# Start-up memsets on the Pool queue of a raw cross-attention kernel, and how they are ordered

A Trainium2 kernel in raw Bass, reviewed for correctness before it was run.

## The reference

~~~python
import numpy as np
import jax
import jax.numpy as jnp
def _softmax(x, axis=-1):
    return jax.nn.softmax(x, axis=axis)
def _gelu(x):
    return jax.nn.gelu(x, approximate=True)
def _silu(x):
    return jax.nn.silu(x)
def _sigmoid(x):
    return jax.nn.sigmoid(x)
def _layernorm(x, axis=-1, eps=1e-05):
    m = jnp.mean(x, axis=axis, keepdims=True)
    v = jnp.var(x, axis=axis, keepdims=True)
    return (x - m) / jnp.sqrt(v + eps)
def _scatter_add(tgt, idx, src, axis=0):
    return tgt.at[idx].add(src)
def _segment_sum(src, seg, n):
    return jax.ops.segment_sum(src, seg, n)
kernel_name = 'mk_xattn_seq_d1_seqx_r4_00811d'
def setup_inputs(seed: int=0):
    np.random.seed(seed)
    _w = jnp.asarray
    def _rec_inputs():
        import jax
        import jax.numpy as jnp
        _rk = jax.random.key(seed)
        x = 7.22e-05 + 1 * jax.random.normal(jax.random.fold_in(_rk, 1), (4, 512, 256), jnp.float32)
        _lenS = 512 - jax.random.randint(jax.random.fold_in(_rk, 7), (4,), 0, max(1, 512 // 4) + 1, jnp.int32)
        _lenS2 = 512 - jax.random.randint(jax.random.fold_in(_rk, 8), (4,), 0, max(1, 512 // 4) + 1, jnp.int32)
        _ctx_1024P = jax.random.normal(jax.random.fold_in(_rk, 11), (4, 16, 256), jnp.float32)
        _ctx_1024c = jax.random.dirichlet(jax.random.fold_in(_rk, 511), 0.3 * jnp.ones((16,), jnp.float32), (4, 512))
        _ctx_1024t = jnp.einsum('bsk,bkd->bsd', _ctx_1024c, _ctx_1024P)
        _ctx_1024t = _ctx_1024t * jax.lax.rsqrt(jnp.mean(jnp.square(_ctx_1024t)) + 1e-12) * 0.953939
        ctx_1024 = 4.13588e-05 + 0.999923 * (_ctx_1024t + 0.3 * jax.random.normal(jax.random.fold_in(_rk, 611), (4, 512, 256), jnp.float32))
        return (x, ctx_1024)
    x, ctx_1024 = _rec_inputs()
    def _L0_xattn_setup():
        import jax, jax.numpy as jnp
        import numpy as np
        H_S = 256
        N_HEADS = 16
        P_S = H_S // N_HEADS
        LN_EPS = 1e-05
        def layer_norm(x, gamma, beta):
            mu = jnp.mean(x, axis=-1, keepdims=True)
            var = jnp.var(x, axis=-1, keepdims=True)
            return (x - mu) * jax.lax.rsqrt(var + LN_EPS) * gamma + beta
        def _split_heads(x):
            b, s, _ = x.shape
            return x.reshape(b, s, N_HEADS, P_S).transpose(0, 2, 1, 3)
        key = jax.random.key(seed)
        ks = jax.random.split(key, 8)
        scale = 1.0 / np.sqrt(H_S)
        B, S = (4, 512)
        return {'q': jax.random.normal(ks[0], (B, S, H_S), jnp.float32), 'k': jax.random.normal(ks[1], (B, S, H_S), jnp.float32), 'v': jax.random.normal(ks[2], (B, S, H_S), jnp.float32), 'ln_q_g': jnp.ones((H_S,), jnp.float32), 'ln_q_b': jnp.zeros((H_S,), jnp.float32), 'ln_k_g': jnp.ones((H_S,), jnp.float32), 'ln_k_b': jnp.zeros((H_S,), jnp.float32), 'ln_v_g': jnp.ones((H_S,), jnp.float32), 'ln_v_b': jnp.zeros((H_S,), jnp.float32), 'w_q': jax.random.normal(ks[3], (H_S, H_S), jnp.float32) * scale, 'w_k': jax.random.normal(ks[4], (H_S, H_S), jnp.float32) * scale, 'w_v': jax.random.normal(ks[5], (H_S, H_S), jnp.float32) * scale, 'w_fc': jax.random.normal(ks[6], (H_S, H_S), jnp.float32) * scale, 'b_fc': jnp.zeros((H_S,), jnp.float32)}
    _L0_xattn_all = _L0_xattn_setup()
    _L0_xattn_in = {k: v for k, v in _L0_xattn_all.items() if k in ('ln_q_g', 'ln_q_b', 'ln_k_g', 'ln_k_b', 'ln_v_g', 'ln_v_b', 'w_q', 'w_k', 'w_v', 'w_fc', 'b_fc')}
    del _L0_xattn_all
    return {'x': x, 'ctx_1024': ctx_1024, 'L0_xattn_ln_q_g': _L0_xattn_in['ln_q_g'], 'L0_xattn_ln_q_b': _L0_xattn_in['ln_q_b'], 'L0_xattn_ln_k_g': _L0_xattn_in['ln_k_g'], 'L0_xattn_ln_k_b': _L0_xattn_in['ln_k_b'], 'L0_xattn_ln_v_g': _L0_xattn_in['ln_v_g'], 'L0_xattn_ln_v_b': _L0_xattn_in['ln_v_b'], 'L0_xattn_w_q': _L0_xattn_in['w_q'], 'L0_xattn_w_k': _L0_xattn_in['w_k'], 'L0_xattn_w_v': _L0_xattn_in['w_v'], 'L0_xattn_w_fc': _L0_xattn_in['w_fc'], 'L0_xattn_b_fc': _L0_xattn_in['b_fc']}
def reference(x, ctx_1024, L0_xattn_ln_q_g, L0_xattn_ln_q_b, L0_xattn_ln_k_g, L0_xattn_ln_k_b, L0_xattn_ln_v_g, L0_xattn_ln_v_b, L0_xattn_w_q, L0_xattn_w_k, L0_xattn_w_v, L0_xattn_w_fc, L0_xattn_b_fc):
    import jax
    import jax.numpy as jnp
    def _L0_xattn_ref(q, k, v, ln_q_g, ln_q_b, ln_k_g, ln_k_b, ln_v_g, ln_v_b, w_q, w_k, w_v, w_fc, b_fc):
        import jax, jax.numpy as jnp
        import numpy as np
        H_S = 256
        N_HEADS = 16
        P_S = H_S // N_HEADS
        LN_EPS = 1e-05
        def layer_norm(x, gamma, beta):
            mu = jnp.mean(x, axis=-1, keepdims=True)
            var = jnp.var(x, axis=-1, keepdims=True)
            return (x - mu) * jax.lax.rsqrt(var + LN_EPS) * gamma + beta
        def _split_heads(x):
            b, s, _ = x.shape
            return x.reshape(b, s, N_HEADS, P_S).transpose(0, 2, 1, 3)
        b, q_l, _ = q.shape
        qh = _split_heads(layer_norm(q, ln_q_g, ln_q_b) @ w_q.T)
        kh = _split_heads(layer_norm(k, ln_k_g, ln_k_b) @ w_k.T)
        vh = _split_heads(layer_norm(v, ln_v_g, ln_v_b) @ w_v.T)
        scores = jnp.einsum('bhqp,bhkp->bhqk', qh, kh) / jnp.sqrt(jnp.float32(P_S))
        attn = jax.nn.softmax(scores, axis=-1)
        ctx = jnp.einsum('bhqk,bhkp->bhqp', attn, vh)
        ctx = ctx.transpose(0, 2, 1, 3).reshape(b, q_l, H_S)
        out = ctx @ w_fc.T + b_fc
        return q + out
    x = _L0_xattn_ref(x, ctx_1024, ctx_1024, L0_xattn_ln_q_g, L0_xattn_ln_q_b, L0_xattn_ln_k_g, L0_xattn_ln_k_b, L0_xattn_ln_v_g, L0_xattn_ln_v_b, L0_xattn_w_q, L0_xattn_w_k, L0_xattn_w_v, L0_xattn_w_fc, L0_xattn_b_fc)
    return x
_drawn_inputs = setup_inputs
def setup_inputs(seed=0):
    import zlib
    import numpy as np
    out = dict(_drawn_inputs(seed))
    spreads = {'L0_xattn_ln_q_g': (1.0, 0.2),
     'L0_xattn_ln_q_b': (0.0, 0.525),
     'L0_xattn_ln_k_g': (1.0, 0.2),
     'L0_xattn_ln_k_b': (0.0, 0.8),
     'L0_xattn_ln_v_g': (1.0, 0.2),
     'L0_xattn_ln_v_b': (0.0, 0.1),
     'L0_xattn_b_fc': (0.0, 0.1)}
    factors = {}
    for name, (base, spread) in spreads.items():
        noise = np.random.default_rng([zlib.crc32(name.encode()), seed]).standard_normal(out[name].shape)
        drawn = base * np.exp(spread * noise) if base else spread * noise
        out[name] = jnp.asarray(drawn.astype(out[name].dtype))
    for name, factor in factors.items():
        out[name] = (out[name] * factor).astype(out[name].dtype)
    return out
~~~

## The kernel before

This version failed with a data race:

~~~text
RaceCondition: Serialization hazard (Pool instruction with Q7 core 0 writing SBUF partitions 96-111 then Pool instruction with Q7 core 6 writing SBUF partitions 96-111): the earlier instruction is Pool instruction #5 and engine Pool is only synchronized with Pool instructions through #4 when the current instruction issues; two Q7 cores both reading, or both writing, the same 16 SBUF partitions at the same time can corrupt data and hang the Pool engine (seen on trn2 hardware). Make the Pool engine wait for the earlier instruction's completion before it issues the current one.
Earlier instruction:
I-643 :  PL Memset out=[dt.bfloat16@ks_set+786432:[[8192, 32], [1, 8192]]] mode=Const constant=16256  update:S[s_ones]++1
Current instruction:
I-644 :  PL Memset out=[dt.float32@v_st_set+16:[[2048, 128], [32, 64], [1, 16]]] mode=Const constant=1065353216  update:S[s_vones]++1
~~~

~~~python
from contextlib import ExitStack
import concourse.bass as bass
from concourse import mybir
F32 = mybir.dt.float32
BF16 = mybir.dt.bfloat16
ALU = mybir.AluOpType
ACT = mybir.ActivationFunctionType
AX = mybir.AxisListType
P = 128
B, S, DM = 4, 512, 256
HEADS, HD = 16, 16
G = 4
UNITS = HEADS // G
T = S // P
FT = DM // P
ROWS = 6 * HD
MROWS = 3
TILES = T * G
LEAD = 24
EPS = 1e-5
SCALE = float(HD) ** -0.5
QPARTS = ((0, 0, 3), (3, 1, 2), (5, 2, 1))
DMA = 16
def build(nc, x, ctx_in, wq, wk, wv, wfc, ln_cols, b_fc, eye, out):
    with ExitStack() as stack:
        def sb(name, shape, dt=F32):
            return stack.enter_context(nc.sbuf_tensor(name, shape, dt))
        def sem(name):
            return stack.enter_context(nc.semaphore(name))
        q_rows = nc.dram_tensor("q_rows", (B, 2, 6, HD, HEADS // 2, S), BF16, kind="Internal").ap()
        k_rows = nc.dram_tensor("k_rows", (B, 2, 6, HD, HEADS // 2, S), BF16, kind="Internal").ap()
        unit_out = nc.dram_tensor("unit_out", (B, UNITS, G, 32, S), F32, kind="Internal").ap()
        recip_rows = nc.dram_tensor("recip_rows", (B, HEADS, S), F32, kind="Internal").ap()
        ident = sb("ident", [P, P])
        ident_b = sb("ident_b", [P, P], BF16)
        w_sb = {n: sb("w_" + n, [P, FT, DM]) for n in ("q", "k", "v", "fc")}
        lnc = sb("lnc", [P, 6, FT])
        bias = sb("bias", [P, DM])
        eps = sb("eps", [P, 1])
        xin = sb("xin", [P, B * T, DM])
        cin = sb("cin", [P, B * T, DM])
        xn = sb("xn", [P, 2, T, DM])
        stats = sb("stats", [P, 2 * T, 6])
        mv = sb("mv", [P, 2 * T, 2])
        std = sb("std", [P, 2 * T])
        newton = sb("newton", [P, 4, 2 * T])
        rstd = sb("rstd", [P, 2 * T])
        lnT = sb("lnT", [P, 3, FT, S])
        parts = sb("parts", [P, 4, 3, S], BF16)
        rest = sb("rest", [P, 2, S])
        v_all = sb("v_all", [P, B * T, DM])
        qs = sb("qs", [P, UNITS, G, S], BF16)
        ks = sb("ks", [P, UNITS, G, S], BF16)
        neg_max = sb("neg_max", [P, 4, G, T])
        m_rest = sb("m_rest", [P, 2, G * T])
        m_parts = sb("m_parts", [P, 2, MROWS, G * T], BF16)
        m_rows = sb("m_rows", [MROWS * G * T, 2, P], BF16)
        v_st = sb("v_st", [P, UNITS, T, G, 32])
        zeros = sb("zeros", [P, T * G * HD])
        probs = sb("probs", [P, 4, G, S])
        o_sb = sb("o_sb", [P, 2, S])
        heads_out = cin[:, :, :].rearrange("p a b -> p (a b)").rearrange("p (h t) -> p h t", h=2)
        sums = sb("sums", [P, B, S // 8])
        recips = sb("recips", [P, B, S // 8])
        r_all = sb("r_all", [P, 2, B * S])
        ctxT = sb("ctxT", [P, 2, 2, S])
        ps = stack.enter_context(nc.psum_tensor("ps", [P, 8, S], F32))
        trn = [ps[:, k] for k in range(4)]
        prj = [ps[:, 4 + k] for k in range(2)]
        vps = [ps[:, 6 + k] for k in range(2)]
        st_ps = [ps[:, k] for k in range(2)]
        mx_ps = [ps[:, 2 + 2 * k:4 + 2 * k] for k in range(2)]
        pv_ps = ps[:, 6]
        mt_ps = ps[:, 7, 0:P // 2].bitcast(BF16)
        s_lx, s_lc, s_cst, s_w = sem("s_lx"), sem("s_lc"), sem("s_cst"), sem("s_w")
        s_ib, s_eps = sem("s_ib"), sem("s_eps")
        s_bs, s_mv, s_sd, s_nw, s_xn = sem("s_bs"), sem("s_mv"), sem("s_sd"), sem("s_nw"), sem("s_xn")
        s_tr, s_tev, s_prj, s_vprj, s_vev = sem("s_tr"), sem("s_tev"), sem("s_prj"), sem("s_vprj"), sem("s_vev")
        s_p1, s_rest, s_p2, s_p3, s_xr = sem("s_p1"), sem("s_rest"), sem("s_p2"), sem("s_p3"), sem("s_xr")
        s_pw = [sem(f"s_pw{k}") for k in range(4)]
        s_load = [sem(f"s_load{g}") for g in range(UNITS)]
        s_mrow = [sem(f"s_mrow{g}") for g in range(UNITS)]
        s_ones, s_vones = sem("s_ones"), sem("s_vones")
        s_mx, s_red, s_mstep, s_mp, s_mt, s_mtev = (sem("s_mx"), sem("s_red"), sem("s_mstep"), sem("s_mp"),
                                                    sem("s_mt"), sem("s_mtev"))
        s_st, s_exp, s_vst, s_pv, s_oev = sem("s_st"), sem("s_exp"), sem("s_vst"), sem("s_pv"), sem("s_oev")
        s_ow = [sem(f"s_ow{k}") for k in range(2)]
        s_ds, s_rc, s_rw, s_rr = sem("s_ds"), sem("s_rc"), sem("s_rw"), sem("s_rr")
        s_ct, s_fc, s_fin, s_out = sem("s_ct"), sem("s_fc"), sem("s_fin"), sem("s_out")
        x_t = x.rearrange("b (t p) d -> b p t d", p=P)
        c_t = ctx_in.rearrange("b (t p) d -> b p t d", p=P)
        out_t = out.rearrange("b (t p) d -> b p t d", p=P)
        s_zero = sem("s_zero")
        s_own = {e: sem("s_own_" + e) for e in ("sp", "dve", "pe")}
        def wait_alone(eng, name, semaphore, value):
            eng.wait_ge(semaphore, value)
            eng.sem_inc(s_own[name], 1)
        block = stack.enter_context(nc.Block())
        @block.sync
        def _(sp):
            def load_inputs(b):
                sp.dma_start(xin[:, bass.ts(b, T)], x_t[b]).then_inc(s_lx, DMA)
                sp.dma_start(cin[:, bass.ts(b, T)], c_t[b]).then_inc(s_lc, DMA)
            def write_parts(b):
                for k in range(4):
                    wait_alone(sp, "sp", s_p3, 4 * b + k + 1)
                    if k < 2:
                        for row, part, n in QPARTS:
                            dst = q_rows[b, k % 2, row:row + n].rearrange("c d h t -> (d h) c t")
                            src = parts[:, k, part, :].unsqueeze(1).to_broadcast([P, n, S])
                            sp.dma_start(dst, src).then_inc(s_pw[k], DMA)
                    else:
                        for row, n in ((0, 3), (3, 2), (5, 1)):
                            dst = k_rows[b, k % 2, row:row + n].rearrange("c d h t -> (d h) c t")
                            sp.dma_start(dst, parts[:, k, 0:n, :]).then_inc(s_pw[k], DMA)
            def load_stacks(b, g):
                wait_alone(sp, "sp", s_pw[g // 2], 3 * DMA * (b + 1))
                wait_alone(sp, "sp", s_pw[2 + g // 2], 3 * DMA * (b + 1))
                for rows, dst in ((q_rows, qs), (k_rows, ks)):
                    sp.dma_start(dst[0:ROWS, g], rows[b, g // 2, :, :, bass.ts(g % 2, G)].rearrange("c d h t -> (c d) h t"))\
                      .then_inc(s_load[g], DMA)
            def write_max_rows(w, slot, par):
                wait_alone(sp, "sp", s_mtev, w + 1)
                sp.dma_start(qs[ROWS:ROWS + MROWS, slot], m_rows[:, par, :]).then_inc(s_mrow[slot], DMA)
            def store_unit(b, g):
                u = UNITS * b + g
                wait_alone(sp, "sp", s_oev, u + 1)
                sp.dma_start(unit_out[b, g].rearrange("j r t -> (j r) t"), o_sb[:, g % 2, :])\
                  .then_inc(s_ow[g % 2], DMA)
                wait_alone(sp, "sp", s_ow[g % 2], DMA * (2 * b + g // 2 + 1))
                wait_alone(sp, "sp", s_ds, 2 * DMA * u)
                rows = 64 * (g % 2)
                sp.dma_start(heads_out[rows:rows + 64, g // 2, bass.ts(b, S)], unit_out[b, g, :, 0:HD, :])\
                  .then_inc(s_ds, DMA)
                sp.dma_start(sums[32 * g:32 * g + 32, b, :],
                             unit_out[b, g, :, HD, :].rearrange("j (c w) -> j c w", c=8)).then_inc(s_ds, DMA)
            def spread_recips(b):
                wait_alone(sp, "sp", s_rc, b + 1)
                sp.dma_start(recip_rows[b].rearrange("h (c w) -> (h c) w", c=8), recips[:, b, :])\
                  .then_inc(s_rw, DMA)
                wait_alone(sp, "sp", s_rw, DMA * (b + 1))
                for half in range(2):
                    src = recip_rows[b, bass.ts(half, HEADS // 2), :].unsqueeze(1)\
                        .to_broadcast([HEADS // 2, HD, S])
                    sp.dma_start(r_all[:, half, bass.ts(b, S)], src).then_inc(s_rr, DMA)
            def batch(b, first=False, last=False):
                for g in range(UNITS):
                    if g and not last:
                        wait_alone(sp, "sp", s_st, TILES * (UNITS * b + g))
                        load_stacks(b + 1, g - 1)
                    if g:
                        store_unit(b, g - 1)
                    if not (last and g == UNITS - 1):
                        write_max_rows(UNITS * b + g + 1, (g + 1) % UNITS, (g + 1) % 2)
                if not first:
                    spread_recips(b - 1)
                if not last:
                    wait_alone(sp, "sp", s_st, TILES * UNITS * (b + 1))
                    load_stacks(b + 1, UNITS - 1)
                store_unit(b, UNITS - 1)
            load_inputs(0)
            sp.dma_start(ident[:, :], eye).then_inc(s_cst, DMA)
            sp.dma_start(lnc[:, :, :], ln_cols).then_inc(s_cst, DMA)
            for n, w in (("q", wq), ("k", wk), ("v", wv), ("fc", wfc)):
                sp.dma_start(w_sb[n][:, :, :], w.rearrange("(f p) n -> p f n", p=P)).then_inc(s_w, DMA)
            sp.dma_start(bias[:, :], b_fc.partition_broadcast(P)).then_inc(s_w, DMA)
            with sp.Fori(0, B - 1) as i:
                wait_alone(sp, "sp", s_lx, DMA * (i + 1))
                wait_alone(sp, "sp", s_lc, DMA * (i + 1))
                load_inputs(i + 1)
                write_parts(i)
            for g in range(UNITS):
                load_stacks(0, g)
            write_parts(B - 1)
            write_max_rows(0, 0, 0)
            batch(0, first=True)
            with sp.Fori(1, B - 1) as b:
                batch(b)
            batch(B - 1, last=True)
            spread_recips(B - 1)
            with sp.Fori(0, B) as b:
                for h in range(2):
                    wait_alone(sp, "sp", s_fin, 2 * b + h + 1)
                    sp.dma_start(out_t[b][:, bass.ts(h, 2)], xin[:, bass.ds(b * T + 2 * h, 2)])\
                      .then_inc(s_out, DMA)
            wait_alone(sp, "sp", s_out, DMA * 2 * B)
        @block.gpsimd
        def _(pool):
            nc.gpsimd.memset(ks[ROWS:P, :, :, :], 1.0).then_inc(s_ones, 1)
            nc.gpsimd.memset(v_st[:, :, :, :, HD:32], 1.0).then_inc(s_vones, 1)
            nc.gpsimd.memset(zeros[:, :], 0.0).then_inc(s_zero, 1)
            pool.wait_ge(s_zero, 1)
            pool.wait_ge(s_w, 5 * DMA)
            with pool.Fori(0, B) as i:
                pool.wait_ge(s_xn, 2 * i + 1)
                nc.gpsimd.tensor_tensor(xin[:, bass.ts(i, T)], xin[:, bass.ts(i, T)],
                                        bias[:, :].unsqueeze(1).to_broadcast([P, T, DM]), ALU.add)\
                  .then_inc(s_xr, 1)
                for k in range(4):
                    pool.wait_ge(s_p2, 4 * i + k + 1)
                    nc.gpsimd.tensor_tensor(parts[:, k, 2, :], rest[:, k % 2, :], parts[:, k, 1, :],
                                            ALU.subtract).then_inc(s_p3, 1)
            pool.wait_ge(s_vev, 2 * B)
            def unit(b, g, first):
                w = UNITS * b + g
                if not first:
                    pool.wait_ge(s_pv, T * (w - UNITS + 1))
                nc.gpsimd.tensor_tensor(
                    v_st[:, g, :, :, 0:HD],
                    v_all[:, bass.ts(b, T), G * HD * g:G * HD * (g + 1)].rearrange("p t (j d) -> p t j d", j=G),
                    zeros[:, :].rearrange("p (t j d) -> p t j d", t=T, j=G), ALU.add).then_inc(s_vst, 1)
                pool.wait_ge(s_red, 2 * T * (w + 1))
                if not (first and g < 2):
                    pool.wait_ge(s_mt, w - 1)
                src = neg_max[:, g, :, :].rearrange("p j t -> p (j t)")
                mp, mr = m_parts[:, g % 2], m_rest[:, :, :]
                nc.gpsimd.tensor_tensor(mp[:, 0, :], src, zeros[:, 0:G * T], ALU.add).then_inc(s_mstep, 1)
                pool.wait_ge(s_mstep, 4 * w + 1)
                nc.gpsimd.tensor_tensor(mr[:, 0, :], src, mp[:, 0, :], ALU.subtract).then_inc(s_mstep, 1)
                pool.wait_ge(s_mstep, 4 * w + 2)
                nc.gpsimd.tensor_tensor(mp[:, 1, :], mr[:, 0, :], zeros[:, 0:G * T], ALU.add).then_inc(s_mstep, 1)
                pool.wait_ge(s_mstep, 4 * w + 3)
                nc.gpsimd.tensor_tensor(mp[:, 2, :], mr[:, 0, :], mp[:, 1, :], ALU.subtract).then_inc(s_mstep, 1)
                pool.wait_ge(s_mstep, 4 * w + 4)
                pool.sem_inc(s_mp, 1)
            for g in range(UNITS):
                unit(0, g, True)
            with pool.Fori(1, B) as b:
                for g in range(UNITS):
                    unit(b, g, False)
            with pool.Fori(0, B // 2) as i:
                for par in range(2):
                    b = 2 * i + par
                    pool.wait_ge(s_rr, 2 * DMA * (b + 1))
                    pool.wait_ge(s_ds, 2 * DMA * UNITS * (b + 1))
                    pool.wait_ge(s_fc, 4 * i)
                    for half in range(2):
                        nc.gpsimd.tensor_tensor(ctxT[:, par, half, :], heads_out[:, half, bass.ts(b, S)],
                                                r_all[:, half, bass.ts(b, S)], ALU.mult).then_inc(s_ct, 1)
        @block.scalar
        def _(act):
            def sqrt_var(b):
                act.wait_ge(s_mv, 2 * b + 2)
                nc.scalar.activation(std[:, :], mv[:, :, 1], ACT.Sqrt, bias=eps[:, 0:1]).then_inc(s_sd, 1)
            def transposed_inputs(b):
                for n in range(3):
                    for f in range(FT):
                        k = FT * min(n, 1) + f
                        act.wait_ge(s_tr, 4 * b + k + 1)
                        if f == 0:
                            if n < 2:
                                act.wait_ge(s_prj, 4 * b)
                            else:
                                act.wait_ge(s_vprj, 2 * b)
                        nc.scalar.activation(lnT[:, n, f, :], trn[k], ACT.Identity,
                                             scale=lnc[:, 2 * n, f:f + 1], bias=lnc[:, 2 * n + 1, f:f + 1])\
                          .then_inc(s_tev, 1)
            def first_parts(b):
                for k in range(4):
                    act.wait_ge(s_prj, 4 * b + k + 1)
                    act.wait_ge(s_pw[k], 3 * DMA * b)
                    nc.scalar.activation(parts[:, k, 0, :], prj[k % 2], ACT.Identity).then_inc(s_p1, 1)
            def values(b):
                for k in range(2):
                    act.wait_ge(s_vprj, 2 * b + k + 1)
                    nc.scalar.activation(v_all[:, bass.ds(b * T + 2 * k, 2)],
                                         vps[k].rearrange("p (t n) -> p t n", t=2), ACT.Identity)\
                      .then_inc(s_vev, 1)
            act.wait_ge(s_eps, 1)
            sqrt_var(0)
            act.wait_ge(s_cst, 2 * DMA)
            with act.Fori(0, B - 1) as i:
                transposed_inputs(i)
                sqrt_var(i + 1)
                first_parts(i)
                values(i)
            transposed_inputs(B - 1)
            first_parts(B - 1)
            values(B - 1)
            def max_rows(b, slot, par):
                act.wait_ge(s_mt, UNITS * b + slot + 1)
                nc.scalar.activation(m_rows[:, par, :], mt_ps[0:MROWS * G * T, :], ACT.Identity)\
                  .then_inc(s_mtev, 1)
            def unit_output(b, g):
                u = UNITS * b + g
                act.wait_ge(s_pv, T * (u + 1))
                act.wait_ge(s_ow[g % 2], DMA * (2 * b + g // 2))
                nc.scalar.activation(o_sb[:, g % 2, :], pv_ps, ACT.Identity).then_inc(s_oev, 1)
            def batch(b, last):
                for g in range(UNITS):
                    for s in range(TILES):
                        q, m = T * g + s // G, TILES * g + s
                        act.wait_ge(s_st, TILES * UNITS * b + m + 1)
                        if s % G == 0:
                            act.wait_ge(s_pv, T * UNITS * b + max(q - 3, 0))
                        nc.scalar.activation(probs[:, q % 4, s % G, :], st_ps[m % 2], ACT.Exp, scale=SCALE)\
                          .then_inc(s_exp, 1)
                        if s == 6 and g:
                            unit_output(b, g - 1)
                        if s == 13 and not (last and g == UNITS - 1):
                            if g:
                                act.wait_ge(s_mrow[g - 1], DMA * (b + 1))
                            else:
                                act.wait_ge(s_mrow[UNITS - 1], DMA * b)
                            max_rows(b, g + 1, (g + 1) % 2)
                unit_output(b, UNITS - 1)
            max_rows(0, 0, 0)
            with act.Fori(0, B - 1) as b:
                batch(b, False)
            batch(B - 1, True)
        @block.vector
        def _(dve):
            def layer_norm(b):
                for n, src, landed in ((0, xin, s_lx), (1, cin, s_lc)):
                    dve.wait_ge(landed, DMA * (b + 1))
                    for t in range(T):
                        last = nc.vector.bn_stats(stats[:, n * T + t, :], src[:, bass.ds(b * T + t, 1)].rearrange("p a d -> p (a d)"))
                    last.then_inc(s_bs, 1)
                    wait_alone(dve, "dve", s_bs, 2 * b + n + 1)
                    for t in range(T):
                        last = nc.vector.bn_aggr(mv[:, n * T + t, :], stats[:, n * T + t, :])
                    last.then_inc(s_mv, 1)
                dve.wait_ge(s_sd, b + 1)
                y, y2, vy2, corr = (newton[:, k, :] for k in range(4))
                nc.vector.reciprocal(y, std[:, :]).then_inc(s_nw, 1)
                dve.wait_ge(s_nw, 5 * b + 1)
                nc.vector.tensor_tensor(y2, y, y, ALU.mult).then_inc(s_nw, 1)
                dve.wait_ge(s_nw, 5 * b + 2)
                nc.vector.scalar_tensor_tensor(out=vy2, in0=mv[:, :, 1], scalar=EPS, in1=y2,
                                               op0=ALU.add, op1=ALU.mult).then_inc(s_nw, 1)
                dve.wait_ge(s_nw, 5 * b + 3)
                nc.vector.tensor_scalar(corr, vy2, -0.5, 1.5, ALU.mult, ALU.add).then_inc(s_nw, 1)
                dve.wait_ge(s_nw, 5 * b + 4)
                nc.vector.tensor_tensor(rstd[:, :], y, corr, ALU.mult).then_inc(s_nw, 1)
                dve.wait_ge(s_nw, 5 * b + 5)
                dve.wait_ge(s_tr, 4 * b)
                for n, src in ((0, xin), (1, cin)):
                    for t in range(T):
                        k = n * T + t
                        last = nc.vector.tensor_scalar(xn[:, n, t, :], src[:, bass.ds(b * T + t, 1)].rearrange("p a d -> p (a d)"), mv[:, k, 0:1],
                                                       rstd[:, k:k + 1], ALU.subtract, ALU.mult)
                    last.then_inc(s_xn, 1)
            def second_parts(b):
                for k in range(4):
                    dve.wait_ge(s_p1, 4 * b + k + 1)
                    dve.wait_ge(s_p3, 4 * b + max(k - 1, 0))
                    nc.vector.tensor_tensor(rest[:, k % 2, :], prj[k % 2], parts[:, k, 0, :], ALU.subtract)\
                      .then_inc(s_rest, 1)
                    dve.wait_ge(s_rest, 4 * b + k + 1)
                    nc.vector.tensor_copy(parts[:, k, 1, :], rest[:, k % 2, :]).then_inc(s_p2, 1)
            nc.vector.memset(eps[:, :], EPS).then_inc(s_eps, 1)
            layer_norm(0)
            dve.wait_ge(s_cst, 2 * DMA)
            nc.vector.tensor_copy(ident_b[:, :], ident[:, :]).then_inc(s_ib, 1)
            with dve.Fori(0, B - 1) as i:
                layer_norm(i + 1)
                second_parts(i)
            second_parts(B - 1)
            def unit_max(b, g, first):
                w = UNITS * b + g
                if not first:
                    dve.wait_ge(s_mp, w - UNITS + 1)
                for t in range(T):
                    for h in range(2):
                        dve.wait_ge(s_mx, 2 * T * w + 2 * t + h + 1)
                        nc.vector.tensor_reduce(neg_max[:, g, 2 * h:2 * h + 2, t], mx_ps[h], AX.X, ALU.max,
                                                negate=True).then_inc(s_red, 1)
            def recip(b):
                dve.wait_ge(s_ds, 2 * DMA * UNITS * (b + 1))
                nc.vector.reciprocal(recips[:, b, :], sums[:, b, :]).then_inc(s_rc, 1)
            for g in range(UNITS):
                unit_max(0, g, True)
            with dve.Fori(1, B) as b:
                for g in range(UNITS):
                    unit_max(b, g, False)
                    if g == 2:
                        recip(b - 1)
            recip(B - 1)
            with dve.Fori(0, B // 2) as i:
                for par in range(2):
                    for h in range(2):
                        k = 2 * par + h
                        dve.wait_ge(s_fc, 4 * i + k + 1)
                        dve.wait_ge(s_xr, B)
                        dst = xin[:, bass.ds(i * 2 * T + 2 * k, 2)]
                        nc.vector.tensor_tensor(dst, ps[:, k, :].rearrange("p (t n) -> p t n", t=2), dst, ALU.add)\
                          .then_inc(s_fin, 1)
        @block.tensor
        def _(pe):
            pe.wait_ge(s_cst, 2 * DMA)
            pe.wait_ge(s_w, 5 * DMA)
            with pe.Fori(0, B) as i:
                pe.wait_ge(s_tev, 6 * i)
                for n in range(2):
                    pe.wait_ge(s_xn, 2 * i + n + 1)
                    for f in range(FT):
                        for t in range(T):
                            last = nc.tensor.transpose(trn[FT * n + f][:, bass.ts(t, P)],
                                                       xn[:, n, t, bass.ts(f, P)], ident[:, :])
                        last.then_inc(s_tr, 1)
                for k in range(4):
                    n, half = k // 2, k % 2
                    pe.wait_ge(s_tev, 6 * i + 2 * n + 2)
                    pe.wait_ge(s_rest, 4 * i + max(k - 1, 0))
                    for f in range(FT):
                        last = nc.tensor.matmul(prj[half], w_sb["qk"[n]][:, f, bass.ts(half, P)], lnT[:, n, f, :],
                                                start=(f == 0), stop=(f == FT - 1))
                    last.then_inc(s_prj, 1)
                pe.wait_ge(s_tev, 6 * i + 6)
                pe.wait_ge(s_vev, 2 * i)
                for t in range(T):
                    for f in range(FT):
                        last = nc.tensor.matmul(vps[t // 2][:, bass.ts(t % 2, DM)], lnT[:, 2, f, bass.ts(t, P)],
                                                w_sb["v"][:, f, :], start=(f == 0), stop=(f == FT - 1))
                    if t % 2:
                        last.then_inc(s_vprj, 1)
            def max_tile(b, n):
                g, t, j = n // TILES, n % TILES // G, n % G
                b, g = b + g // UNITS, g % UNITS
                if n % TILES == 0:
                    pe.wait_ge(s_load[g], 2 * DMA * (b + 1))
                if j % 2 == 0 and not (isinstance(b, int) and b == 0 and n < 4):
                    pe.wait_ge(s_red, (TILES * UNITS * b + n % (TILES * UNITS)) // 2 - 1 if isinstance(b, int)
                               else TILES * UNITS // 2 * b + n % (TILES * UNITS) // 2 - 1)
                r = nc.tensor.matmul(mx_ps[j // 2][:, j % 2, :], qs[0:ROWS, g, j, bass.ts(t, P)], ks[0:ROWS, g, j, :],
                                     start=True, stop=True)
                if j % 2:
                    r.then_inc(s_mx, 1)
            def max_transpose(b, slot, par):
                w = UNITS * b + slot
                pe.wait_ge(s_mp, w + 1)
                wait_alone(pe, "pe", s_mtev, w)
                nc.tensor.transpose(mt_ps[0:MROWS * G * T, :], m_parts[:, par].rearrange("p c n -> p (c n)"),
                                    ident_b[:, :]).then_inc(s_mt, 1)
            def score_tile(b, m):
                g, t, j = m // TILES, m % TILES // G, m % G
                if m % TILES == 0:
                    pe.wait_ge(s_mrow[g], DMA * (b + 1))
                if m > 1:
                    pe.wait_ge(s_exp, TILES * UNITS * b + m - 1)
                elif m == 0:
                    pe.wait_ge(s_exp, TILES * UNITS * b)
                nc.tensor.matmul(st_ps[m % 2], ks[0:ROWS + MROWS, g, j, bass.ts(t, P)], qs[0:ROWS + MROWS, g, j, :],
                                 start=True, stop=True).then_inc(s_st, 1)
            def values_product(b, q):
                g, t = q // T, q % T
                u = UNITS * b + g
                if t == 0:
                    pe.wait_ge(s_vst, u + 1)
                    pe.wait_ge(s_oev, u)
                pe.wait_ge(s_exp, TILES * UNITS * b + G * (q + 1))
                for j in range(G):
                    last = nc.tensor.matmul(pv_ps[32 * j:32 * j + 32, :], v_st[:, g, t, j, :], probs[:, q % 4, j, :],
                                            start=(t == 0), stop=(t == T - 1))
                last.then_inc(s_pv, 1)
            def batch(b, last):
                for q in range(T * UNITS):
                    for m in range(G * q, G * q + G):
                        if not last or m + LEAD < TILES * UNITS:
                            max_tile(b, m + LEAD)
                        score_tile(b, m)
                    if q:
                        values_product(b, q - 1)
                    if q % T == T - 2 and not (last and q > T * UNITS - T):
                        max_transpose(b, q // T + 1, (q // T + 1) % 2)
                values_product(b, T * UNITS - 1)
            pe.wait_ge(s_rest, 4 * B)
            pe.wait_ge(s_vev, 2 * B)
            pe.wait_ge(s_ones, 1)
            pe.wait_ge(s_vones, 1)
            pe.wait_ge(s_ib, 1)
            for n in range(LEAD):
                max_tile(0, n)
            max_transpose(0, 0, 0)
            with pe.Fori(0, B - 1) as b:
                batch(b, False)
            batch(B - 1, True)
            pe.wait_ge(s_oev, B * UNITS)
            with pe.Fori(0, B // 2) as i:
                for par in range(2):
                    pe.wait_ge(s_ct, 4 * i + 2 * par + 2)
                    if par == 0:
                        pe.wait_ge(s_fin, 4 * i)
                    for t in range(T):
                        for half in range(2):
                            last = nc.tensor.matmul(ps[:, 2 * par + t // 2, bass.ts(t % 2, DM)],
                                                    ctxT[:, par, half, bass.ts(t, P)], w_sb["fc"][:, half, :],
                                                    start=(half == 0), stop=(half == 1))
                        if t % 2:
                            last.then_inc(s_fc, 1)
def kernel(x, ctx_1024, L0_xattn_ln_q_g, L0_xattn_ln_q_b, L0_xattn_ln_k_g, L0_xattn_ln_k_b, L0_xattn_ln_v_g,
           L0_xattn_ln_v_b, L0_xattn_w_q, L0_xattn_w_k, L0_xattn_w_v, L0_xattn_w_fc, L0_xattn_b_fc):
    import numpy as np
    import concourse.bacc as bacc
    from concourse.bass_utils import run_bass_kernel_spmd
    def by_dimension(w):
        return np.ascontiguousarray(np.asarray(w).T.reshape(DM, 2, HEADS // 2, HD).transpose(0, 1, 3, 2)
                                    .reshape(DM, DM))
    vectors = (L0_xattn_ln_q_g, L0_xattn_ln_q_b, L0_xattn_ln_k_g, L0_xattn_ln_k_b, L0_xattn_ln_v_g, L0_xattn_ln_v_b)
    arrays = {
        "x": np.asarray(x),
        "context": np.asarray(ctx_1024),
        "wqT": by_dimension(L0_xattn_w_q),
        "wkT": by_dimension(L0_xattn_w_k),
        "wvT": np.ascontiguousarray(np.asarray(L0_xattn_w_v).T),
        "wfcT": np.ascontiguousarray(np.asarray(L0_xattn_w_fc).T),
        "ln_cols": np.ascontiguousarray(np.stack([np.asarray(v).reshape(FT, P) for v in vectors]).transpose(2, 0, 1)),
        "b_fc": np.asarray(L0_xattn_b_fc),
        "eye": np.eye(P, dtype=np.float32),
    }
    nc = bacc.Bacc("TRN2", target_bir_lowering=False, num_devices=1)
    args = [nc.dram_tensor(n, a.shape, mybir.dt.from_np(a.dtype), kind="ExternalInput").ap()
            for n, a in arrays.items()]
    out = nc.dram_tensor("out", (B, S, DM), F32, kind="ExternalOutput").ap()
    build(nc, *args, out)
    result = run_bass_kernel_spmd(nc, [arrays], core_ids=[0])
    return result.results[0]["out"]
~~~

## The change

The kernel computes layer-normalised 16-head cross-attention with a residual, using hand-placed semaphores on all five engines. Pool first fills `ks` rows 96 to 127 with ones, which carry the subtracted row maximum. It then fills the ones columns of `v_st`, which yield the softmax sums, and a `zeros` tile. The change makes Pool wait for the first fill to complete before the second starts, so that two Q7 cores do not write the same 16 partitions at once.

~~~diff
--- before.py
+++ after.py
@@ -186,8 +186,9 @@
             wait_alone(sp, "sp", s_out, DMA * 2 * B)
         @block.gpsimd
         def _(pool):
             nc.gpsimd.memset(ks[ROWS:P, :, :, :], 1.0).then_inc(s_ones, 1)
+            pool.wait_ge(s_ones, 1)
             nc.gpsimd.memset(v_st[:, :, :, :, HD:32], 1.0).then_inc(s_vones, 1)
             nc.gpsimd.memset(zeros[:, :], 0.0).then_inc(s_zero, 1)
             pool.wait_ge(s_zero, 1)
             pool.wait_ge(s_w, 5 * DMA)
~~~

## The check

The check is the build for the chip, then a run in the instruction-level simulator with its race detector on. The run must end, and the outputs must be finite and agree with the reference within bounds. The ways it can end:

A. it passes
B. a data race: two accesses to the same memory (SBUF, PSUM or DRAM) that nothing orders, a PSUM bank conflict among them
C. a semaphore race: a wait that different increments can meet, or an increment or clear that is not ordered with a wait and can change what the wait sees
D. deadlock or hang: instructions wait on each other for ever, whether the build finds the cycle, the simulator stops, or the run times out
E. NaN or inf turns up in an output or on the way
F. wrong values: finite, but they differ from the reference by more than the check allows
G. a read of memory that was never written or still holds another tile's data, or an access out of bounds
H. the build refuses the kernel: no space, an operand or instruction that the hardware rules do not allow, or a check of the builder such as low-precision accumulation
I. the chip stops the program with an error

## The review, before the run

**The changed place.** `ks[ROWS:P]` starts at partition 96, so by the tool message core 0 writes partitions 96–111. `v_st` covers all 128 partitions, so there core 6 writes 96–111. The new `pool.wait_ge(s_ones, 1)` waits on the increment attached to the `ks` memset, which is a true completion. Pool alone raises `s_ones`, once, and PE's later `wait_ge(s_ones, 1)` is unaffected. The wait cannot hang, because the memset depends on nothing. Every later Pool instruction covers all 128 partitions, so the core mapping never changes again. `zeros` is fenced by `s_zero`.

**Phase 1.**
- `stats`, `mv` and the Newton chain are each fenced by `s_bs`, `s_mv`/`s_sd` and five `s_nw` steps per batch.
- `xn` reuse waits for `s_tr >= 4b`. `lnT` reuse waits for `s_prj >= 4b` and `s_vprj >= 2b`.
- `prj[k%2]` waits for `s_rest >= 4i+k-1`, which is the last read of step k-2.
- `rest[k%2]` waits for Pool through `s_p3`. `parts[:, k]` waits for `s_pw[k] >= 48b`, the full count of three DMAs.
- `load_inputs(i+1)` is issued before `write_parts(i)`, so DVE's early `layer_norm(i+1)` does not deadlock.

**Phase 2 counts.**
- Max pair p waits for `s_red >= p-1`, right for two bank pairs. DVE raises 8 per unit and Pool waits for `8(w+1)`.
- With `LEAD = 24`, tiles up to 16g+35 are issued before the transpose of unit g+1, which needs tiles up to 16g+31.
- Batch b+1 max tiles start at m=40. SP has loaded slot 0 after `s_st >= 16(4b+1)`.
- `st_ps` waits for `s_exp >= m-1`. `probs[q%4]` waits for `s_pv >= 16b+q-3`. `pv_ps` waits for `s_oev >= u`.
- `m_rows[par]` waits for the DMA of w-2, and `m_parts` for `s_mt >= w-1`.
- `recip(b-1)` after `unit_max(b, 2)` needs `store_unit(b-1, 3)`, which needs nothing of DVE in batch b beyond `unit_max(b, 0)` and `unit_max(b, 1)`, so there is no cycle.

**PSUM.** Phase 2 starts after `s_rest >= 4B` and `s_vev >= 2B`, which free all eight banks. The four `pv_ps` outputs start at partitions 0, 32, 64 and 96. The Trainium skill's PSUM page makes the written bits clear per bank and quadrant, so the four open groups do not erase one another. Before phase 3, `s_mp >= 16` implies all 128 reductions are done.

**Aliasing and layout.** `heads_out` reuses `cin`, but SP reaches its first write through `s_oev`, which follows PE's wait on all DVE work. The permutation (half, d, h), the six row products, the maximum rows (c, j, t, p) and the reciprocal spread (h, d) all agree. `cin`, `sums`, `qs` rows 96–98 and the ones columns are written before they are read.

**Numerics.** Three bf16 parts with six products keep about fp32 accuracy. Exp arguments are at most about zero, and the sums are positive.

**Least trusted place.** `spread_recips` puts two DMAs per batch on `s_rr`, and SP never waits for them before the next batch adds two more. Pool waits for intermediate values: `pool.wait_ge(s_rr, 2 * DMA * (b + 1))`.

When Pool waits for 32, batches 0 and 1 have probably both been issued, so 64 increments could serve that wait. The Trainium skill's DMA page warns about exactly this sharing. `s_lx`, `s_ds`, `s_ow` and `s_rw` are all drained by SP; `s_rr` is not.

In time, batch 0's spread lands a whole batch before batch 1's. SP's later `s_rw` and `s_ow` waits follow it on the same queue. The data should therefore be right, but a strict detector could object.

The changed hazard is closed, and the remaining waits balance apart from that one doubt.

A 0.63, B 0.10, C 0.14, D 0.03, E 0.01, F 0.05, G 0.02, H 0.01, I 0.01

Forecast: A

## The result

The version failed with a semaphore race.

~~~text
SemaphoreRace: Pool (I-899) waits for semaphore $151 s_rr >= 32, which can be met by SP (I-478) (incremented it to 16), SP (I-489) (incremented it to 32) and also by SP (I-478) (incremented it to 48), SP (I-489) (incremented it to 64): on hardware the wait may pass after either.
~~~

## The repair

A later version passed the same check. Against the failing version:

~~~diff
--- before.py
+++ after.py
@@ -139,6 +139,7 @@
                 sp.dma_start(recip_rows[b].rearrange("h (c w) -> (h c) w", c=8), recips[:, b, :])\
                   .then_inc(s_rw, DMA)
                 wait_alone(sp, "sp", s_rw, DMA * (b + 1))
+                wait_alone(sp, "sp", s_rr, 2 * DMA * b)
                 for half in range(2):
                     src = recip_rows[b, bass.ts(half, HEADS // 2), :].unsqueeze(1)\
                         .to_broadcast([HEADS // 2, HD, S])
~~~

## Why

**The fault.** Two DMAs per batch raise `s_rr` in `spread_recips`: `sp.dma_start(r_all[:, half, bass.ts(b, S)], src).then_inc(s_rr, DMA)`, for `half` 0 and 1. Each pair adds 32. The only wait on `s_rr` in the failing version is Pool's, in its last loop: `pool.wait_ge(s_rr, 2 * DMA * (b + 1))`, with thresholds 32, 64, 96 and 128. SP never waits on `s_rr`, and until all four pairs are issued nothing makes SP wait until Pool has passed a threshold.

**The count.** `spread_recips(b - 1)` sits in `batch(b)`. The loop `with sp.Fori(1, B - 1) as b:` runs b = 1 and b = 2, so one pair of instructions serves batches 0 and 1. That fits the message, which lists I-478 and I-489 twice: to 16 and 32, then to 48 and 64. The later pairs are written separately, in `batch(B - 1, last=True)` and in the final `spread_recips(B - 1)`.

**How the message comes about.** Pool's first wait is for 32. The author's intended source is the batch 0 pair. The batch 1 pair is issued with no wait on `s_rr` between, so by the checker's account its increments are free to fill the count as well. The number 32 then no longer says which two transfers landed. Pool could read `r_all` for batch 0 on the strength of batch 1's increments.

SP does wait on other things between the pairs, among them `s_ow` and `s_ds` in `store_unit`, `s_rc`, and `s_rw` for the staging write. Those waits name other semaphores, and the message shows that the checker does not take them as proof that the earlier `s_rr` increments have landed.

**The repair.** The added line `wait_alone(sp, "sp", s_rr, 2 * DMA * b)` stands before the two transfers. For batch 0 it asks for 0 and passes at once. For batches 1, 2 and 3 it asks for 32, 64 and 96, the full total of all earlier pairs. A new pair therefore cannot start until the previous one has landed completely. The count reaches 32 only through the batch 0 pair, 64 only once the batch 1 pair is in, and so on.

The two transfers inside a pair may still finish in either order. That is harmless, since Pool waits for their sum. The line cannot hang, because it waits for SP's own transfers, already issued, which wait on nobody.

This is a real ordering and not a silencing of the check: the count regains its meaning. It uses the form that `store_unit` already has for `s_ds`: `wait_alone(sp, "sp", s_ds, 2 * DMA * u)`.

**What has nothing to do with it.** The change under review, `pool.wait_ge(s_ones, 1)`, orders the `ks` and `v_st` memsets. The earlier Pool hazard is no longer the reported failure. The `s_rr` lines are the same in the version before; that version stopped on the other message first. The later version keeps the memset wait and adds one line, and it passed.

**What is not settled.** The runs do not show whether the numbers in the failing version would have been right. The checker objected, and no values from that version are shown.

## On a chip

Harm on a chip looks unlikely but was not run. The Trainium skill's DMA page warns that DMAs in flight on one semaphore can satisfy a wait early, yet it also says each completion increment lands only after every earlier write from that DMA engine, and between two pairs SP waits for the full count of a 128-partition `unit_out` store on the same queue, which by the page's rule should use all 16 engines. The argument rests on that engine count, which no run shown here confirms.

## The review in hindsight

The review named the cause exactly but forecast A and gave C only 0.14. It found the two unwaited DMAs, quoted Pool's wait, and wrote that "64 increments could serve that wait", which is the count in the message.

The step that went wrong is the weight given to "In time, batch 0's spread lands a whole batch before batch 1's. SP's later `s_rw` and `s_ow` waits follow it on the same queue." It answered whether the data would be right, and let that lower the chance of a semaphore race. It assumed without proof that elapsed time and waits on other semaphores might count as ordering for `s_rr`.

The code held the deciding test. A search for `s_rr` finds its creation, the DMA line and Pool's wait, and nothing else. So no wait on that semaphore, and no dependency on Pool's `s_rr` wait, lies between one pair and the next. The review's own contrast, that `s_lx`, `s_ds`, `s_ow` and `s_rw` are drained and `s_rr` is not, pointed to C.

Its finding that the memset hazard was closed was right.

## What to carry to other kernels

For every semaphore that several DMAs raise over a loop and on which some wait names an intermediate value rather than the total, ask whether the next round's increments can start before the previous round's full count has been waited for, either by the issuer or through a chain that includes a wait on that semaphore. Elapsed time, or waits on other semaphores of the same queue, did not satisfy the race detector here. When a fix clears one race, check the remaining counters again, since each failing run here reported one fault and unchanged lines may hold the next one.
